# A change to a kernel

A Trainium2 kernel in raw Bass. Each change is traced through the code before it is run; then its result is given, and at the end why.

## The inputs

The reference program's inputs, by name, type and shape:

~~~text
x: float32 [4096, 128]
adj: float32 [4096, 4096]
L0_gnn_W_l: float32 [128, 128]
L0_gnn_W_r: float32 [128, 128]
L0_gnn_W_h: float32 [128, 128]
L0_gnn_W_g: float32 [128, 128]
L0_gnn_gamma: float32 [1]
L1_gnn_d_list: float32 [3, 4096]
L1_gnn_weight: float32 [128, 128]
L1_gnn_filt: float32 [3, 4096]
L1_gnn_bias: float32 [128]
~~~

## The kernel

This version passes the check below. Parts that the changes do not touch are left out, as marked.

~~~python
import concourse.bass as bass
from concourse import mybir
from contextlib import ExitStack
def preln_attention_graph_kernel(nc, x, adj, w_l, w_r, w_h, w_g, gamma, d_list, weight, filt, bias, out):
    f32, f32r = mybir.dt.float32, mybir.dt.float32r
    ALU, ACT, AX = mybir.AluOpType, mybir.ActivationFunctionType, mybir.AxisListType
    N, D = x.shape
    P = 128
    SQ = 32
    NQ = P // SQ
    TILES = N // P
    HALF = N // 2
    SEG = HALF // NQ
    HT = TILES // 2
    EPS = 1e-5
    ROWS = 512
    BLOCKS = ROWS // SQ
    CT = ROWS // P
    GC = HALF // ROWS
    UT = 2
    UNITS = HT // UT
    UE = UT * ROWS
    LU = 4
    LOADS = UNITS // LU
    NT, NH, NL = 4, 8, 4
    LOAD_INC = 16 * NQ
    POOL_E = 704
    POOL_E_SINGLE = 832
    WHOLE = (1, 5)
    RT = 4
    RG = HT // RT
    GROUPS = ((0, (0, 1), False),
# ... lines 33 to 37 left out
    DUAL = [[x[2] and j == len(x[1]) - 1 for j in range(len(x[1]))] for x in GROUPS]
    FIRST_VISIT = [GC * sum(len(x[1]) for x in GROUPS[:g]) for g in range(len(GROUPS))]
    QR = 256
    QCH = N // QR
    QT = QR // P
    SG = 1024
    SUNITS = QT * (N // SG)
    PK = 2
    PUNITS = TILES // PK
    NPT = 4
    HU = PUNITS // 2
    TURN_AHEAD, HI_AHEAD = 4, 2
    EXP_AT = (1, 2, 3, 4, 6, 8, 10, 12)
    SCORE_AT = (2, 4, 6, 8, 10, 12, 14, 15)
    EXPS = len(EXP_AT)
    ctx = ExitStack()
    with ctx:
        def sb(name, shape, dt=f32):
            return ctx.enter_context(nc.sbuf_tensor(name, shape, dt))
        def sem(name):
            return ctx.enter_context(nc.semaphore(name))
        stat_hi = sb("stat_hi", [P, TILES, D], f32r)
        stat_lo = sb("stat_lo", [P, TILES, D], f32r)
# ... lines 61 to 67 left out
        probT = split[:, p0:p0 + NPT * PK * 2 * QR].rearrange("p (n k h r) -> p n k h r", n=NPT, k=PK, h=2)
# ... lines 69 to 76 left out
        LE = LU * UE
# ... lines 78 to 81 left out
        xs = raw[:, 0:TILES * D].rearrange("p (t d) -> p t d", d=D)
# ... lines 83 to 88 left out
        ident = sb("ident", [P, P])
        whg = sb("whg", [P, D])
        w1_sb = whg
        g_hi = sb("g_hi", [P, D], f32r)
        g_lo = sb("g_lo", [P, D], f32r)
        bias_sb = sb("bias_sb", [P, CT, D])
        scale = sb("scale", [P, TILES])
        stats = sb("stats", [P, TILES, 6])
        mom = sb("mom", [P, 6, TILES])
# ... lines 98 to 109 left out
        turned_p = [t[:, :, :].rearrange("p t d -> p (t d)") for t in (hn, outb, bias_sb)] + [h2T[:, :]]
        WT = UT * len(WHOLE)
# ... lines 112 to 115 left out
        bank = [ctx.enter_context(nc.psum_tensor(f"bank{i}", [P, 2 * 512], f32)) for i in range(4)]
        sco_ps = [bank[0], bank[1]]
        pv_ps = [bank[2][:, 0:512], bank[2][:, 512:1024]]
        q_ps = bank[3][:, 0:QR]
        att_ps = bank[3][:, 512:512 + QT * D]
        one = [bank[i // 2][:, 512 * (i % 2):512 * (i % 2) + 512] for i in range(8)]
        acc_ps, dual_ps = bank[0], bank[1]
        row_ps, h2_ps, xw_ps = one[4], one[5], one[6]
        st_ps = [one[7], one[6]]
        x_in = sem("x_in"); resid_in = sem("resid_in"); w_in = sem("w_in")
        ident_set = sem("ident_set"); ident_ok = sem("ident_ok")
        dve_step = sem("dve_step")
        stats_ok = sem("stats_ok"); norm_ok = sem("norm_ok"); srow_ok = sem("srow_ok"); products_ok = sem("products_ok")
        key_hi_ok = sem("key_hi_ok")
        pe_setup = sem("pe_setup")
        var_ok = sem("var_ok"); std_ok = sem("std_ok")
        h_ok = sem("h_ok"); hT_ps = sem("hT_ps"); keyT_done = sem("keyT_done"); stat_done = sem("stat_done")
        q_raw = sem("q_raw"); q_split = sem("q_split"); qh_ok = sem("qh_ok")
        sco_raw = sem("sco_raw"); sco_out = sem("sco_out"); max_ok = sem("max_ok"); exp_ok = sem("exp_ok")
        p_moved = [sem(f"p_moved{i}") for i in range(2)]
        p_turned = sem("p_turned"); rsum_ok = sem("rsum_ok"); late_in = sem("late_in"); pT_hi_ok = sem("pT_hi_ok"); pT_ok = sem("pT_ok"); pv_unit = sem("pv_unit")
        bt_half_ok = sem("bt_half_ok"); bt_ok = sem("bt_ok"); att_raw = sem("att_raw"); att_ok = sem("att_ok")
        adj_loaded = [sem(f"adj_loaded{i}") for i in range(LOADS)]
        adj_turned = sem("adj_turned"); hi_ok = sem("hi_ok"); lo_dve = sem("lo_dve"); lo_pool = sem("lo_pool")
        unit_done = sem("unit_done")
        acc_out = sem("acc_out"); dual_out = sem("dual_out"); rows_raw = sem("rows_raw"); rows_ok = sem("rows_ok")
        var2_ok = sem("var2_ok"); std2_ok = sem("std2_ok"); hn_ok = sem("hn_ok")
# ... lines 143 to 154 left out
        def wait(eng, s, value):
            if isinstance(value, int) and value <= 0:
                return
            eng.wait_ge(s, value + 1 if any(s is x for xs_ in from_one.values() for x in xs_) else value)
        def passes(eng, chunk, flush):
            last = None
            for g in range(len(GROUPS)):
                chunk(g, 0, last)
                with eng.Fori(1, GC) as k:
                    chunk(g, k, (g, k - 1))
                last = (g, GC - 1)
            flush(last)
        def visit_number(g, k, j):
            return FIRST_VISIT[g] + len(GROUPS[g][1]) * k + j
        def is_whole(g, j, u):
            return u in WHOLE and not DUAL[g][j]
        def split_count(g, j, u):
            return 2 if u and is_whole(g, j, u - 1) else 1
        def ahead(before, plan, u):
            for pos, step in plan:
                if pos == u:
                    step()
        def at(c, size):
            return slice(c, c + size) if isinstance(c, int) else bass.ds(c, size)
        def stacked(t2d, b):
            return t2d[:, P * b:P * (b + 1)]
        def key_columns(kT, g):
            v = kT.rearrange("p (h q b s) -> p h b q s", h=2, q=NQ, s=SQ)
            return v[:, g // (HT // 4), 4 * (g % (HT // 4)):4 * (g % (HT // 4)) + 4]
        def stacked_rows(yh, q):
            return yh.rearrange("p (b q s) -> p q b s", q=NQ, s=SQ)[:, at(q, 1)].rearrange("p q b s -> p (q b) s")
        def tile_of(t3d, t):
            return t3d[:, t, :] if isinstance(t, int) else t3d[:, bass.ds(t, 1), :].rearrange("p a d -> p (a d)")
        W_LOADS = 4 + 1 + 2 * 2 * NQ
        LATE_LOADS = CT + 1
        MOVE_INC = 16 * NQ * NQ
        block = ctx.enter_context(nc.Block())
        @block.sync
        def _(sp):
            start_counts(sp, "sync")
            xq = x.rearrange("(h q b s) d -> h q s b d", h=2, q=NQ, s=SQ)
            for h in range(2):
                for q in range(NQ):
                    sp.dma_start(xs[SQ * q:SQ * (q + 1), HT * h:HT * (h + 1), :], xq[h, q]).then_inc(x_in, 16)
            for t, w in ((wl_sb, w_l), (wr_sb, w_r), (wh_sb, w_h), (wg_sb, w_g)):
                sp.dma_start(t, w[:, :]).then_inc(w_in, 16)
            sp.dma_start(gamma_sb[:, :], gamma[None, :].to_broadcast([P, 1])).then_inc(w_in, 16)
            for t, w in ((dl, d_list), (fl, filt)):
                for h in range(2):
                    for q in range(NQ):
                        sp.dma_start(t[HT * h:HT * (h + 1), :, SQ * q:SQ * (q + 1)],
                                     w.rearrange("j (h q b s) -> h q b j s", h=2, q=NQ, s=SQ)[h, q]).then_inc(w_in, 16)
            sp.dma_start(resid[:, :, :], x.rearrange("(t p) d -> p t d", p=P)).then_inc(resid_in, 16)
            def move(c, h):
                for i in range(2):
                    wait(sp, exp_ok, PUNITS * c + HU * (i + 1))
                    wait(sp, p_turned, PUNITS * c + HU * (i + 1))
                    for a in range(NQ):
                        for q in range(NQ):
                            src = scores[SQ * a:SQ * (a + 1), h, :, HALF * i + SEG * q:HALF * i + SEG * (q + 1)]
                            dst = moved[SQ * q:SQ * (q + 1), i].rearrange("s (t a w) -> s t a w", t=QT, a=NQ)
                            sp.dma_start(dst[:, :, a].bitcast(f32), src).then_inc(p_moved[i], 16)
            move(0, 0)
            move(1, 1)
            with sp.Fori(2, QCH - 1, 2) as c:
                move(c, 0)
                move(c + 1, 1)
            wait(sp, att_raw, QCH)
            sp.dma_start(w1_sb[:, :], weight[:, :]).then_inc(late_in, 16)
            wait(sp, pT_ok, PUNITS * QCH)
            for t in range(CT):
                sp.dma_start(bias_sb[:, t, :], bias[None, :].to_broadcast([P, D])).then_inc(late_in, 16)
            av = adj.rearrange("(c a r) (h q l w) -> q h c l r a w", a=BLOCKS, r=SQ, h=2, q=NQ, l=LOADS)
            def load(g, k, j, l, rows):
                cols = GROUPS[g][1]
                v = visit_number(g, k, j)
                if isinstance(v, int) and v == 0:
                    for i in range(2):
                        sp.wait_ge(p_moved[i], MOVE_INC * (QCH - 1 + l))
                else:
                    wait(sp, adj_turned, UNITS * v + LU * l - (LOADS - 1) * LU)
                dst = adj_in[l].rearrange("p (a w) -> p a w", a=BLOCKS)
                for q in reversed(range(NQ)):
                    src = av[q, cols[j], at(rows, 1), l]
                    sp.dma_start(dst[SQ * q:SQ * (q + 1)], src.rearrange("c r a w -> (c r) a w"))\
                      .then_inc(adj_loaded[l], 16)
            def chunk(g, k, after):
                rows = GC * GROUPS[g][0] + k
                if not isinstance(k, int):
                    rows = sp.snap(rows)
                for j in range(len(GROUPS[g][1])):
                    for l in range(LOADS):
                        load(g, k, j, l, rows)
            passes(sp, chunk, lambda after: None)
            wait(sp, stored, 16 * 2 * GC)
        @block.gpsimd
        def _(pool):
            nc.gpsimd.memset(eps_sb[:, :], EPS).then_inc(ident_ok, 1)
            nc.gpsimd.memset(ident[:, :], 0.0).then_inc(ident_set, 1)
            pool.wait_ge(ident_set, 1)
            nc.gpsimd.affine_select(out=ident[:, :], in_=ident[:, :], compare_op=ALU.not_equal, fill=1.0,
                                    base=0, pattern=[[-1, P]], channel_multiplier=1).then_inc(ident_ok, 1)
            def add_whole(dst, hi, lo, half):
                for w, u in enumerate(WHOLE):
                    t = HT * half + UT * u
                    nc.gpsimd.tensor_tensor(dst[half][:, UT * w:UT * (w + 1), :], hi[:, t:t + UT, :].bitcast(f32),
                                            lo[:, t:t + UT, :].bitcast(f32), ALU.add).then_inc(whole_ok, 1)
            def prob_low(c):
                for u in range(PUNITS):
                    wait(pool, pT_hi_ok, PUNITS * c + u + 1)
                    s = probT[:, u % NPT]
                    nc.gpsimd.tensor_tensor(s[:, :, 1, :], turned_p[u % NPT].rearrange("p (k r) -> p k r", k=PK),
                                            s[:, :, 0, :].bitcast(f32), ALU.subtract).then_inc(pT_ok, 1)
            prob_low(0)
            with pool.Fori(1, QCH) as c:
                prob_low(c)
            for i in range(2):
                pool.wait_ge(p_moved[i], MOVE_INC * QCH)
            add_whole(h_whole, stat_hi, stat_lo, 0)
            pool.wait_ge(pT_ok, PUNITS * QCH)
            add_whole(h_whole, stat_hi, stat_lo, 1)
            def chunk(g, k, after):
                for j in range(len(GROUPS[g][1])):
                    e = POOL_E if DUAL[g][j] else POOL_E_SINGLE
                    for u in range(UNITS):
                        if g == 2 and isinstance(k, int) and u == UNITS - 1:
                            pool.wait_ge(st_lo, 2 * RG)
                            add_whole(xw_whole, xw_hi, xw_lo, 0)
                        if is_whole(g, j, u):
                            continue
                        n = UNITS * visit_number(g, k, j) + u
                        wait(pool, hi_ok, n + 1)
                        wait(pool, unit_done, n - NL + 1)
                        nc.gpsimd.tensor_tensor(adj_lo[u % NL][:, 0:e], turned[u % NT][:, 0:e],
                                                adj_hi[u % NH][:, 0:e].bitcast(f32), ALU.subtract)\
                          .then_inc(lo_pool, split_count(g, j, u))
            passes(pool, chunk, lambda after: None)
        @block.vector
        def _(dve):
            start_counts(dve, "vector")
            count = [0]
            def link(ins):
                count[0] = count[0] + 1
                ins.then_inc(dve_step, 1)
                dve.wait_ge(dve_step, count[0])
            def mean_and_var(t0, t1):
                m = [mom[:, i, t0:t1] for i in range(6)]
                s = stats[:, t0:t1, :]
                link(nc.vector.tensor_tensor(m[0], s[:, :, 1], s[:, :, 4], ALU.add))
                link(nc.vector.tensor_tensor(m[1], s[:, :, 1], s[:, :, 4], ALU.subtract))
                link(nc.vector.tensor_tensor(m[3], s[:, :, 2], s[:, :, 5], ALU.add))
                link(nc.vector.tensor_scalar(m[2], m[0], 0.5, None, ALU.mult))
                link(nc.vector.scalar_tensor_tensor(m[4], m[1], 0.25, m[1], ALU.mult, ALU.mult))
                return nc.vector.scalar_tensor_tensor(m[5], m[3], 1.0 / D, m[4], ALU.mult, ALU.add)
            dve.wait_ge(x_in, 16 * 2 * NQ)
            with dve.Fori(0, TILES - 3, 4) as t0:
                for t in range(4):
                    nc.vector.bn_stats(tile_of(stats, t0 + t), tile_of(xs, t0 + t)).then_inc(stats_ok, 1)
            dve.wait_ge(stats_ok, TILES)
            mean_and_var(0, TILES).then_inc(var_ok, 1)
            dve.wait_ge(std_ok, 1)
            link(nc.vector.reciprocal(mom[:, 1, :], mom[:, 0, :]))
            with dve.Fori(0, TILES - 3, 4) as t0:
                for t in range(4):
                    nc.vector.tensor_scalar(tile_of(xs, t0 + t), tile_of(xs, t0 + t), mom[:, 2, at(t0 + t, 1)],
                                            mom[:, 1, at(t0 + t, 1)], ALU.subtract, ALU.mult).then_inc(norm_ok, 1)
            dve.wait_ge(norm_ok, TILES)
            G = TILES // 4
            for g in range(4):
                h = xs[:, G * g:G * (g + 1), :]
                nc.vector.tensor_scalar(h, h, 0.0, None, ALU.max).then_inc(h_ok, 1)
            for g in range(4):
                dve.wait_ge(stat_done, g + 1)
                last = nc.vector.tensor_tensor(stat_lo[:, G * g:G * (g + 1), :], xs[:, G * g:G * (g + 1), :],
                                               stat_hi[:, G * g:G * (g + 1), :].bitcast(f32), ALU.subtract)
            link(last)
            dve.wait_ge(w_in, 16 * W_LOADS)
            link(nc.vector.tensor_tensor(fl[:, :, :], dl[:, :, :], fl[:, :, :], ALU.mult))
            link(nc.vector.tensor_tensor(fl[:, :, :], fl[:, :, :], dl[:, :, :], ALU.mult))
            link(nc.vector.tensor_tensor(srow, fl[:, 0, :], fl[:, 1, :], ALU.add))
            nc.vector.tensor_tensor(srow, srow, fl[:, 2, :], ALU.add).then_inc(srow_ok, 1)
            dve.wait_ge(pe_setup, 1)
            nc.vector.tensor_copy(wT[:, :, :], one[0][:, 0:3 * D].rearrange("p (a d) -> p a d", a=3))\
              .then_inc(products_ok, 1)
            dve.wait_ge(pe_setup, 2)
            link(nc.vector.tensor_copy(g_hi[:, :], one[1][:, 0:D]))
            link(nc.vector.tensor_tensor(g_lo[:, :], one[1][:, 0:D], g_hi[:, :].bitcast(f32), ALU.subtract))
            link(nc.vector.tensor_copy(whg[:, :], one[1][:, D:2 * D]))
            nc.vector.tensor_copy(scale[:, :], one[1][:, 2 * D:2 * D + TILES]).then_inc(products_ok, 1)
            for g in range(TILES // 4):
                dve.wait_ge(key_hi_ok, g + 1)
                hi = key_columns(keyT_hi, g)
                lo = key_columns(keyT_lo, g)
                ps = one[2 + g % 2].rearrange("p (b q s) -> p b q s", b=4, q=NQ)
                nc.vector.tensor_tensor(lo, ps, hi.bitcast(f32), ALU.subtract).then_inc(keyT_done, 1)
            dve.wait_ge(resid_in, 16)
            def q_part(c):
                wait(dve, qh_ok, c + 1)
                nc.vector.tensor_tensor(q_lo, q_ps, q_hi.bitcast(f32), ALU.subtract).then_inc(q_split, 1)
            def score_move(c, h, u):
                t, g = u // (N // SG), u % (N // SG)
                if u == 0:
                    for i in range(2):
                        wait(dve, p_moved[i], MOVE_INC * (c - 1))
                wait(dve, sco_raw, SUNITS * c + u + 1)
                nc.vector.tensor_scalar(scores[:, h, t, SG * g:SG * (g + 1)], sco_ps[u % 2][:, :], -1.0, None,
                                        ALU.mult, ALU.min, accum_out=pmin[:, h, u:u + 1]).then_inc(sco_out, 1)
                if u == SUNITS - 1:
                    wait(dve, sco_out, SUNITS * (c + 1))
                    wait(dve, exp_ok, PUNITS * (c - 1))
                    nc.vector.tensor_reduce(nmax[:, h, :], pmin[:, h, :].rearrange("p (t g) -> p t g", t=QT),
                                            AX.X, ALU.min).then_inc(max_ok, 1)
            def prob_turn(c, u):
                i = u // HU
                if u % HU == 0:
                    wait(dve, p_moved[i], MOVE_INC * (c + 1))
                wait(dve, pT_ok, PUNITS * c + u - NPT + 1)
                src = moved[:, i].bitcast(f32).rearrange("p (a b s) -> p b a s", a=QT * NQ, s=SQ)
                nc.vector.transpose(turned_p[u % NPT].rearrange("p (k a s) -> p k a s", k=PK, s=SQ),
                                    src[:, PK * (u % HU):PK * (u % HU) + PK]).then_inc(p_turned, 1)
            def bt_part(c, h):
                wait(dve, bt_half_ok, c + 1)
                nc.vector.tensor_tensor(btT, pv_ps[h][:, 0:QR], bt_half, ALU.add).then_inc(bt_ok, 1)
            def coef_part(c, h, base):
                wait(dve, exp_ok, PUNITS * (c + 1))
                nc.vector.tensor_reduce(rsum[:, h, :], rpart[:, h, :].rearrange("p (i t g) -> p t i g", i=2, t=QT),
                                        AX.XY, ALU.add).then_inc(rsum_ok, 1)
                wait(dve, rsum_ok, c + 1)
                count[0] = base
                link(nc.vector.reciprocal(coef[:, h, :], rsum[:, h, :]))
                link(nc.vector.tensor_scalar(coef[:, h, :], coef[:, h, :], gamma_sb[:, 0:1], None, ALU.mult))
            def att_part(c, h):
                wait(dve, att_raw, c + 1)
                for t in range(QT):
                    r = tile_of(resid, QT * c + t)
                    last = nc.vector.scalar_tensor_tensor(r, att_ps[:, D * t:D * (t + 1)], coef[:, h, t:t + 1], r,
                                                          ALU.mult, ALU.add)
                last.then_inc(att_ok, 1)
            base0 = count[0]
            LINKS = 2
            def scores_alone(c):
                q_part(c)
                for u in range(SUNITS):
                    score_move(c, c % 2, u)
            def step(c, h, more_scores=True, more_probs=True, before=True):
                for u in range(PUNITS):
                    if u == 0:
                        coef_part(c, h, base0 + LINKS * c)
                    if u == 1 and more_scores:
                        q_part(c + 2)
                    if u == 2 and before:
                        bt_part(c - 1, 1 - h)
                    if u == 8 and before:
                        att_part(c - 1, 1 - h)
                    if u + TURN_AHEAD < PUNITS:
                        prob_turn(c, u + TURN_AHEAD)
                    elif more_probs:
                        prob_turn(c + 1, u + TURN_AHEAD - PUNITS)
                    if u in SCORE_AT and more_scores:
                        score_move(c + 2, h, SCORE_AT.index(u))
            scores_alone(0)
            scores_alone(1)
            for u in range(TURN_AHEAD):
                prob_turn(0, u)
            step(0, 0, before=False)
            with dve.Fori(1, QCH - 4, 2) as c:
                step(c, 1)
                step(c + 1, 0)
            step(QCH - 3, 1)
            step(QCH - 2, 0, more_scores=False)
            step(QCH - 1, 1, more_scores=False, more_probs=False)
            bt_part(QCH - 1, 1)
            att_part(QCH - 1, 1)
            dve.wait_ge(att_ok, QCH)
            def turn(v, u):
                n = UNITS * v + u
                l = u // LU
                if u % LU == 0:
                    wait(dve, adj_loaded[l], LOAD_INC * (v + 1))
                if u in WHOLE:
                    wait(dve, unit_done, n - NT + 1)
                else:
                    wait(dve, hi_ok, n - NT + 1)
                    wait(dve, lo_pool, n - NT + 1)
                    wait(dve, lo_dve, n - NT + 1)
                src = adj_in[l].rearrange("p (a b s) -> p b a s", a=BLOCKS, s=SQ)[:, UT * (u % LU):UT * (u % LU) + UT]
                dst = turned[u % NT].rearrange("p (b a s) -> p b a s", b=UT, s=SQ)
                nc.vector.transpose(dst, src).then_inc(adj_turned, 1)
# ... lines 443 to 450 left out
            LN_LINKS = 1 + 5 + 1
# ... lines 452 to 488 left out
            def restack(g, i):
                m = RG * g + i
                ps = st_ps[i % 2].rearrange("p (t d) -> p t d", t=RT)
                t0 = HT * GROUPS[g][0] + RT * i
                if g < 2:
                    dve.wait_ge(st_hi, m + 1)
                    nc.vector.tensor_tensor(xw_lo[:, t0:t0 + RT, :], ps, xw_hi[:, t0:t0 + RT, :].bitcast(f32),
                                            ALU.subtract).then_inc(st_lo, 1)
                else:
                    dve.wait_ge(st_raw, m + 1)
                    dve.wait_ge(st_lo, m)
                    for t in range(RT):
                        last = nc.vector.tensor_scalar(zrow[:, t, :], ps[:, t, :], scale[:, t0 + t:t0 + t + 1], None,
                                                       ALU.mult)
                    last.then_inc(z_ok, 1)
                    dve.wait_ge(st_hi, m + 1)
                    nc.vector.tensor_tensor(stat_lo[:, t0:t0 + RT, :], zrow[:, :, :],
                                            stat_hi[:, t0:t0 + RT, :].bitcast(f32), ALU.subtract).then_inc(st_lo, 1)
            def plan_of(after, g):
                if not after:
                    return []
                a, k = after
                first, second = {1: (4, 5), 2: (3, 3)}.get(g, (6, 8)) if a < g else (6, 8)
                plan = []
                if a < 2:
                    c = GC * a + k
                    plan = [(first, lambda: rows_first(c)), (second, lambda: rows_second(c))]
                elif a == 2:
                    plan = [(4, lambda: add_y(k))]
                elif a == 3:
                    plan = [(7, lambda: add_part(k))]
                else:
                    plan = [(6, lambda: rows_out(a, k))]
                if a < g and a < 4:
                    start, by = {0: (8, 1), 1: (3, 0), 2: (5, 1), 3: (6, 1)}[a]
                    plan += [(start + by * i, lambda i=i: restack(a, i)) for i in range(RG)]
                return plan
            turn(0, 0)
            def chunk(g, k, after):
                plan = plan_of(after, g)
                for j in range(len(GROUPS[g][1])):
                    v = visit_number(g, k, j)
                    for u in range(UNITS):
                        ahead(after, plan, UNITS * j + u)
                        if u < UNITS - 1:
                            turn(v, u + 1)
                        elif not (g == len(GROUPS) - 1 and isinstance(k, int) and k == GC - 1):
                            turn(v + 1, 0)
                        if not is_whole(g, j, u):
                            low(g, j, v, u)
            def flush(after):
                rows_out(*after)
            last = None
# ... lines 542 to 550 left out
        @block.scalar
        def _(act):
            start_counts(act, "scalar")
            act.wait_ge(ident_ok, 2)
            act.wait_ge(var_ok, 1)
            nc.scalar.activation(mom[:, 0, :], mom[:, 5, :], ACT.Sqrt, bias=eps_sb[:, 0:1]).then_inc(std_ok, 1)
            G = TILES // 4
            for g in range(4):
                act.wait_ge(h_ok, g + 1)
                nc.scalar.activation(stat_hi[:, G * g:G * (g + 1), :], xs[:, G * g:G * (g + 1), :],
                                     ACT.Copy).then_inc(stat_done, 1)
            for g in range(TILES // 4):
                act.wait_ge(hT_ps, g + 1)
                hi = key_columns(keyT_hi, g)
                ps = one[2 + g % 2].rearrange("p (b q s) -> p b q s", b=4, q=NQ)
                nc.scalar.activation(hi, ps, ACT.Copy).then_inc(key_hi_ok, 1)
            def q_part(c):
                wait(act, q_raw, c + 1)
                wait(act, sco_raw, SUNITS * c)
                nc.scalar.activation(q_hi, q_ps, ACT.Copy).then_inc(qh_ok, 1)
            def exp_piece(c, h, e):
# ... lines 572 to 574 left out
                if e == 0:
                    wait(act, rsum_ok, c - 1)
                nc.scalar.activation(s, s, ACT.Exp, bias=nmax[:, h, t:t + 1], scale=-1.0,
                                     accum_out=rpart[:, h, e:e + 1]).then_inc(exp_ok, PUNITS // EXPS)
            def prob_hi(c, u):
                n = PUNITS * c + u
                wait(act, p_turned, PUNITS + n + 1)
                wait(act, pv_unit, n - NPT + 1)
                nc.scalar.activation(probT[:, u % NPT][:, :, 0, :],
                                     turned_p[u % NPT].rearrange("p (k r) -> p k r", k=PK), ACT.Copy)\
                  .then_inc(pT_hi_ok, 1)
            def bt_part(c, h):
                wait(act, pv_unit, PUNITS * (c + 1))
                wait(act, bt_ok, c)
                nc.scalar.activation(bt_half, pv_ps[h][:, QR:2 * QR], ACT.Copy).then_inc(bt_half_ok, 1)
            def step(c, h, more_scores=True, more_probs=True, before=True):
                for u in range(PUNITS):
                    if u == 0 and more_scores:
                        q_part(c + 2)
                    if u == 1 and before:
                        bt_part(c - 1, 1 - h)
                    if u + HI_AHEAD < PUNITS:
                        prob_hi(c, u + HI_AHEAD)
                    elif more_probs:
                        prob_hi(c + 1, u + HI_AHEAD - PUNITS)
                    if more_probs and u in EXP_AT:
                        exp_piece(c + 1, 1 - h, EXP_AT.index(u))
# ... lines 602 to 661 left out
            def restack(g, i):
                m = RG * g + i
                half = GROUPS[g][0]
                t0 = HT * half + RT * i
                rows = st_ps[i % 2].rearrange("p (t d) -> p t d", t=RT) if g < 2 else zrow
                if g < 2:
                    act.wait_ge(st_raw, m + 1)
                else:
                    act.wait_ge(z_ok, m - 2 * RG + 1)
                for w, u in enumerate(WHOLE):
                    if UT * u // RT == i and g > 0:
                        t = UT * u - RT * i
                        nc.scalar.activation((xw_whole if g < 2 else z_whole)[half][:, UT * w:UT * (w + 1), :],
                                             rows[:, t:t + UT, :], ACT.Copy)
                if g < 2:
                    nc.scalar.activation(xw_hi[:, t0:t0 + RT, :], st_ps[i % 2].rearrange("p (t d) -> p t d", t=RT),
                                         ACT.Copy).then_inc(st_hi, 1)
                else:
                    nc.scalar.activation(stat_hi[:, t0:t0 + RT, :], zrow[:, :, :], ACT.Copy).then_inc(st_hi, 1)
            def plan_of(after, g):
# ... lines 682 to 701 left out
                return plan
            def chunk(g, k, after):
                plan = plan_of(after, g)
                for j in range(len(GROUPS[g][1])):
                    for u in range(UNITS):
                        ahead(after, plan, UNITS * j + u)
                        if is_whole(g, j, u):
                            continue
                        n = UNITS * visit_number(g, k, j) + u
                        wait(act, adj_turned, n + 1)
                        wait(act, unit_done, n - NH + 1)
                        nc.scalar.activation(adj_hi[u % NH], turned[u % NT], ACT.Copy)\
                          .then_inc(hi_ok, split_count(g, j, u))
            def flush(after):
                take(*after)
                store(*after)
            passes(act, chunk, flush)
        @block.tensor
        def _(pe):
            start_counts(pe, "tensor")
            mm, tr = nc.tensor.matmul, nc.tensor.transpose
            pe.wait_ge(ident_ok, 2)
            pe.wait_ge(w_in, 16 * W_LOADS)
            for i, w in enumerate((wl_sb, wr_sb, wh_sb)):
                last = tr(one[0][:, D * i:D * (i + 1)], w, ident[:, :])
            last.then_inc(pe_setup, 1)
            for g in range(TILES // 4):
                pe.wait_ge(h_ok, g // 2 + 1)
                wait(pe, keyT_done, g - 1)
                for b in range(4):
                    last = tr(one[2 + g % 2][:, P * b:P * (b + 1)], xs[:, 4 * g + b, :], ident[:, :])
                last.then_inc(hT_ps, 1)
                if g == 1:
                    pe.wait_ge(products_ok, 1)
                    pe.wait_ge(srow_ok, 1)
                    mm(one[1][:, 0:D], wT[:, 0, :], wT[:, 1, :], start=True, stop=True)
                    mm(one[1][:, D:2 * D], wT[:, 2, :], wg_sb, start=True, stop=True)
                    tr(one[1][:, 2 * D:2 * D + TILES], srow, ident[0:TILES, 0:TILES]).then_inc(pe_setup, 1)
            def queries(c):
                wait(pe, q_split, c)
# ... lines 742 to 753 left out
                        col = SG * g + 512 * j
                        last = mm(sco_ps[u % 2][:, 512 * j:512 * (j + 1)], a[:, P * t:P * (t + 1)],
                                  k[:, col:col + 512], start=s, stop=e)
                last.then_inc(sco_raw, 1)
            def prob_use(c, h, u):
                wait(pe, pT_ok, PUNITS * c + u + 1)
                if u == 0:
                    wait(pe, bt_ok, c - 1)
                for k in range(PK):
                    b = PK * u + k
                    s = probT[:, u % NPT, k]
                    both = s.rearrange("p h r -> p (h r)")
                    if b == 0:
                        mm(pv_ps[h], stat_hi[:, b, :], both, start=True, stop=False)
                        last = mm(pv_ps[h][:, 0:QR], stat_lo[:, b, :], s[:, 0, :], start=False, stop=False)
                    else:
                        mm(pv_ps[h][:, 0:QR], stat_lo[:, b, :], s[:, 0, :], start=False, stop=False)
                        last = mm(pv_ps[h], stat_hi[:, b, :], both, start=False, stop=b == TILES - 1)
                last.then_inc(pv_unit, 1)
            def att_rows(c):
                wait(pe, bt_ok, c + 1)
                wait(pe, att_ok, c)
                for t in range(QT):
                    last = mm(att_ps[:, D * t:D * (t + 1)], btT[:, P * t:P * (t + 1)], whg[:, :], start=True, stop=True)
                last.then_inc(att_raw, 1)
            pe.wait_ge(products_ok, 2)
            pe.wait_ge(keyT_done, TILES // 4)
            for c in range(2):
                queries(c)
                for u in range(SUNITS):
                    score_unit(c, u)
            queries(2)
            def step(c, h, more_scores=True, more_queries=True, before=True):
                for u in range(PUNITS):
                    if u == 6 and before:
                        att_rows(c - 1)
                    prob_use(c, h, u)
                    if u in SCORE_AT and more_scores:
                        score_unit(c + 2, SCORE_AT.index(u))
                if more_queries:
                    queries(c + 3)
            step(0, 0, before=False)
            with pe.Fori(1, QCH - 4, 2) as c:
                step(c, 1)
                step(c + 1, 0)
            step(QCH - 3, 1, more_queries=False)
            step(QCH - 2, 0, more_scores=False, more_queries=False)
            step(QCH - 1, 1, more_scores=False, more_queries=False)
            att_rows(QCH - 1)
            pe.wait_ge(late_in, 16 * LATE_LOADS)
            stats_of = ((stat_hi, stat_lo), (stat_hi, stat_lo), (xw_hi, xw_lo), (xw_hi, xw_lo),
                        (stat_hi, stat_lo), (stat_hi, stat_lo))
            whole_of = (h_whole, h_whole, xw_whole, xw_whole, z_whole, z_whole)
            whole_made = {(0, 0): 0, (0, 1): 2, (3, 0): 4}
            dual_stats_of = {1: (xw_hi, xw_lo), 3: (stat_hi, stat_lo)}
            def unit(g, k, j, u, acc, dual):
# ... lines 810 to 855 left out
            def norm_cols(c):
                wait(pe, hn_ok, c + 1)
                wait(pe, h2T_ok, c)
                for t in range(CT):
                    last = tr(h2_ps[:, P * t:P * (t + 1)], hn[:, t, :], ident[:, :])
                last.then_inc(h2_raw, 1)
            def times_weight(c):
                wait(pe, h2T_ok, c + 1)
                wait(pe, xw_out, c)
                mm(xw_ps, w1_sb[:, :], h2T[:, :], start=True, stop=True).then_inc(xw_raw, 1)
            def restack(g, i):
                m = RG * g + i
                if i == 0:
                    if g < 2:
                        wait(pe, xw_out, GC * (g + 1))
                    elif g == 2:
                        wait(pe, y_ok, GC)
                    else:
                        wait(pe, acc_out, 4 * GC)
                wait(pe, st_lo, m - 1)
                for t in range(RT):
                    last = tr(st_ps[i % 2][:, P * t:P * (t + 1)], stacked(xwT if g < 2 else yT, RT * i + t), ident[:, :])
                last.then_inc(st_raw, 1)
            def plan_of(after, g):
                if not after:
                    return []
                a, k = after
                c = GC * a + k
                plan = []
                if a < 2:
                    at_rows, at_norm, at_weight = {1: (2, 5, 6), 2: (0, 0, 0)}.get(g) if a < g else (3, 8, 11)
                    plan = [(at_rows, lambda: sum_rows(a, k)), (at_norm, lambda: norm_cols(c)),
                            (at_weight, lambda: times_weight(c))]
                elif a == 3:
                    plan = [(5, lambda: part_rows(k))]
                elif a > 3:
                    plan = [(4, lambda: sum_rows(a, k))]
                if a < g and a < 4:
                    start, by = {0: (7, 1), 1: (0, 0), 2: (4, 1), 3: (5, 1)}[a]
                    plan += [(start + by * i, lambda i=i: restack(a, i)) for i in range(RG)]
                    if a == 1:
                        plan += [(0, lambda: pe.wait_ge(st_lo, 2 * RG))]
                return plan
            def chunk(g, k, after):
                plan = plan_of(after, g)
                acc = acc_ps[:, at(512 * (k % 2), 512)]
                wait(pe, acc_out, GC * g + k - 1)
                for j in range(len(GROUPS[g][1])):
                    dual = None
                    if GROUPS[g][2] and j == 1:
                        dual = dual_ps[:, at(512 * (k % 2), 512)]
                        wait(pe, dual_out, GC * (g // 2) + k - 1)
                    for u in range(UNITS):
                        ahead(after, plan, UNITS * j + u)
                        unit(g, k, j, u, acc, dual)
            passes(pe, chunk, lambda after: sum_rows(*after))
_INS = ['x', 'adj', 'L0_gnn_W_l', 'L0_gnn_W_r', 'L0_gnn_W_h', 'L0_gnn_W_g', 'L0_gnn_gamma', 'L1_gnn_d_list',
        'L1_gnn_weight', 'L1_gnn_filt', 'L1_gnn_bias']
_OUTS = [((4096, 128), 'float32')]
def kernel(**inputs):
# ... lines 916 to 921 left out
    for name in _INS:
        a = _np.ascontiguousarray(inputs[name])
        arrays[f"in_{name}_dram"] = a
        args.append(nc.dram_tensor(f"in_{name}_dram", a.shape, _mybir.dt.from_np(a.dtype), kind="ExternalInput").ap())
    for i, (shape, dtype) in enumerate(_OUTS):
        dt = _mybir.dt.from_np(_np.dtype(dtype))
        args.append(nc.dram_tensor(f"out_{i}_dram", shape, dt, kind="ExternalOutput").ap())
# ... lines 929 to 932 left out
~~~

## The check

Each version is built for the chip and then run in the instruction-level simulator with its race detector on. The run must end, and the outputs must be finite and agree with the reference within bounds. A version can fail by a data race, a semaphore race, a deadlock, NaN or inf, wrong values, a read of memory that it has not written, or a refusal by the build. The simulator fills memory that was never written with NaN and refuses most reads of bytes that still belong to an earlier tile.

## Change 1, to the kernel above

~~~diff
--- before.py
+++ after.py
@@ -122,10 +122,10 @@
         acc_ps, dual_ps = bank[0], bank[1]
         row_ps, h2_ps, xw_ps = one[4], one[5], one[6]
         st_ps = [one[7], one[6]]
-        x_in = sem("x_in"); resid_in = sem("resid_in"); w_in = sem("w_in")
+        x_in = [sem(f"x_in{i}") for i in range(2)]; resid_in = sem("resid_in"); w_in = sem("w_in")
         ident_set = sem("ident_set"); ident_ok = sem("ident_ok")
         dve_step = sem("dve_step")
-        stats_ok = sem("stats_ok"); norm_ok = sem("norm_ok"); srow_ok = sem("srow_ok"); products_ok = sem("products_ok")
+        stats_ok = sem("stats_ok"); norm_ok = sem("norm_ok"); rstd_ok = sem("rstd_ok"); h_low = sem("h_low"); srow_ok = sem("srow_ok"); products_ok = sem("products_ok")
         key_hi_ok = sem("key_hi_ok")
         pe_setup = sem("pe_setup")
         var_ok = sem("var_ok"); std_ok = sem("std_ok")
@@ -133,7 +133,7 @@
         q_raw = sem("q_raw"); q_split = sem("q_split"); qh_ok = sem("qh_ok")
         sco_raw = sem("sco_raw"); sco_out = sem("sco_out"); max_ok = sem("max_ok"); exp_ok = sem("exp_ok")
         p_moved = [sem(f"p_moved{i}") for i in range(2)]
-        p_turned = sem("p_turned"); rsum_ok = sem("rsum_ok"); late_in = sem("late_in"); pT_hi_ok = sem("pT_hi_ok"); pT_ok = sem("pT_ok"); pv_unit = sem("pv_unit")
+        p_turned = sem("p_turned"); rsum_ok = sem("rsum_ok"); pT_dve = sem("pT_dve"); late_in = sem("late_in"); pT_hi_ok = sem("pT_hi_ok"); pT_ok = sem("pT_ok"); pv_unit = sem("pv_unit")
         bt_half_ok = sem("bt_half_ok"); bt_ok = sem("bt_ok"); att_raw = sem("att_raw"); att_ok = sem("att_ok")
         adj_loaded = [sem(f"adj_loaded{i}") for i in range(LOADS)]
         adj_turned = sem("adj_turned"); hi_ok = sem("hi_ok"); lo_dve = sem("lo_dve"); lo_pool = sem("lo_pool")
@@ -195,7 +195,7 @@
             xq = x.rearrange("(h q b s) d -> h q s b d", h=2, q=NQ, s=SQ)
             for h in range(2):
                 for q in range(NQ):
-                    sp.dma_start(xs[SQ * q:SQ * (q + 1), HT * h:HT * (h + 1), :], xq[h, q]).then_inc(x_in, 16)
+                    sp.dma_start(xs[SQ * q:SQ * (q + 1), HT * h:HT * (h + 1), :], xq[h, q]).then_inc(x_in[h], 16)
             for t, w in ((wl_sb, w_l), (wr_sb, w_r), (wh_sb, w_h), (wg_sb, w_g)):
                 sp.dma_start(t, w[:, :]).then_inc(w_in, 16)
             sp.dma_start(gamma_sb[:, :], gamma[None, :].to_broadcast([P, 1])).then_inc(w_in, 16)
@@ -214,16 +214,18 @@
                             src = scores[SQ * a:SQ * (a + 1), h, :, HALF * i + SEG * q:HALF * i + SEG * (q + 1)]
                             dst = moved[SQ * q:SQ * (q + 1), i].rearrange("s (t a w) -> s t a w", t=QT, a=NQ)
                             sp.dma_start(dst[:, :, a].bitcast(f32), src).then_inc(p_moved[i], 16)
+            def late_loads():
+                wait(sp, att_raw, QCH)
+                sp.dma_start(w1_sb[:, :], weight[:, :]).then_inc(late_in, 16)
+                sp.wait_ge(pT_ok, PUNITS * QCH)
+                sp.wait_ge(pT_dve, 2 * PUNITS)
+                for t in range(CT):
+                    sp.dma_start(bias_sb[:, t, :], bias[None, :].to_broadcast([P, D])).then_inc(late_in, 16)
             move(0, 0)
             move(1, 1)
             with sp.Fori(2, QCH - 1, 2) as c:
                 move(c, 0)
                 move(c + 1, 1)
-            wait(sp, att_raw, QCH)
-            sp.dma_start(w1_sb[:, :], weight[:, :]).then_inc(late_in, 16)
-            wait(sp, pT_ok, PUNITS * QCH)
-            for t in range(CT):
-                sp.dma_start(bias_sb[:, t, :], bias[None, :].to_broadcast([P, D])).then_inc(late_in, 16)
             av = adj.rearrange("(c a r) (h q l w) -> q h c l r a w", a=BLOCKS, r=SQ, h=2, q=NQ, l=LOADS)
             def load(g, k, j, l, rows):
                 cols = GROUPS[g][1]
@@ -245,6 +247,8 @@
                 for j in range(len(GROUPS[g][1])):
                     for l in range(LOADS):
                         load(g, k, j, l, rows)
+                    if not after and j == 0:
+                        late_loads()
             passes(sp, chunk, lambda after: None)
             wait(sp, stored, 16 * 2 * GC)
         @block.gpsimd
@@ -259,19 +263,23 @@
                     t = HT * half + UT * u
                     nc.gpsimd.tensor_tensor(dst[half][:, UT * w:UT * (w + 1), :], hi[:, t:t + UT, :].bitcast(f32),
                                             lo[:, t:t + UT, :].bitcast(f32), ALU.add).then_inc(whole_ok, 1)
-            def prob_low(c):
+            def prob_low(c, tiles):
                 for u in range(PUNITS):
                     wait(pool, pT_hi_ok, PUNITS * c + u + 1)
-                    s = probT[:, u % NPT]
-                    nc.gpsimd.tensor_tensor(s[:, :, 1, :], turned_p[u % NPT].rearrange("p (k r) -> p k r", k=PK),
+                    s = probT[:, u % NPT, 0:tiles]
+                    nc.gpsimd.tensor_tensor(s[:, :, 1, :],
+                                            turned_p[u % NPT].rearrange("p (k r) -> p k r", k=PK)[:, 0:tiles],
                                             s[:, :, 0, :].bitcast(f32), ALU.subtract).then_inc(pT_ok, 1)
-            prob_low(0)
-            with pool.Fori(1, QCH) as c:
-                prob_low(c)
+            prob_low(0, PK)
+            with pool.Fori(1, QCH - 2) as c:
+                prob_low(c, PK)
+            prob_low(QCH - 2, 1)
+            prob_low(QCH - 1, 1)
             for i in range(2):
                 pool.wait_ge(p_moved[i], MOVE_INC * QCH)
             add_whole(h_whole, stat_hi, stat_lo, 0)
             pool.wait_ge(pT_ok, PUNITS * QCH)
+            pool.wait_ge(pT_dve, 2 * PUNITS)
             add_whole(h_whole, stat_hi, stat_lo, 1)
             def chunk(g, k, after):
                 for j in range(len(GROUPS[g][1])):
@@ -306,28 +314,13 @@
                 link(nc.vector.tensor_scalar(m[2], m[0], 0.5, None, ALU.mult))
                 link(nc.vector.scalar_tensor_tensor(m[4], m[1], 0.25, m[1], ALU.mult, ALU.mult))
                 return nc.vector.scalar_tensor_tensor(m[5], m[3], 1.0 / D, m[4], ALU.mult, ALU.add)
-            dve.wait_ge(x_in, 16 * 2 * NQ)
-            with dve.Fori(0, TILES - 3, 4) as t0:
-                for t in range(4):
-                    nc.vector.bn_stats(tile_of(stats, t0 + t), tile_of(xs, t0 + t)).then_inc(stats_ok, 1)
+            for h in range(2):
+                dve.wait_ge(x_in[h], 16 * NQ)
+                with dve.Fori(HT * h, HT * (h + 1) - 7, 8) as t0:
+                    for t in range(8):
+                        nc.vector.bn_stats(tile_of(stats, t0 + t), tile_of(xs, t0 + t)).then_inc(stats_ok, 1)
             dve.wait_ge(stats_ok, TILES)
             mean_and_var(0, TILES).then_inc(var_ok, 1)
-            dve.wait_ge(std_ok, 1)
-            link(nc.vector.reciprocal(mom[:, 1, :], mom[:, 0, :]))
-            with dve.Fori(0, TILES - 3, 4) as t0:
-                for t in range(4):
-                    nc.vector.tensor_scalar(tile_of(xs, t0 + t), tile_of(xs, t0 + t), mom[:, 2, at(t0 + t, 1)],
-                                            mom[:, 1, at(t0 + t, 1)], ALU.subtract, ALU.mult).then_inc(norm_ok, 1)
-            dve.wait_ge(norm_ok, TILES)
-            G = TILES // 4
-            for g in range(4):
-                h = xs[:, G * g:G * (g + 1), :]
-                nc.vector.tensor_scalar(h, h, 0.0, None, ALU.max).then_inc(h_ok, 1)
-            for g in range(4):
-                dve.wait_ge(stat_done, g + 1)
-                last = nc.vector.tensor_tensor(stat_lo[:, G * g:G * (g + 1), :], xs[:, G * g:G * (g + 1), :],
-                                               stat_hi[:, G * g:G * (g + 1), :].bitcast(f32), ALU.subtract)
-            link(last)
             dve.wait_ge(w_in, 16 * W_LOADS)
             link(nc.vector.tensor_tensor(fl[:, :, :], dl[:, :, :], fl[:, :, :], ALU.mult))
             link(nc.vector.tensor_tensor(fl[:, :, :], fl[:, :, :], dl[:, :, :], ALU.mult))
@@ -336,6 +329,24 @@
             dve.wait_ge(pe_setup, 1)
             nc.vector.tensor_copy(wT[:, :, :], one[0][:, 0:3 * D].rearrange("p (a d) -> p a d", a=3))\
               .then_inc(products_ok, 1)
+            dve.wait_ge(std_ok, 1)
+            link(nc.vector.reciprocal(mom[:, 1, :], mom[:, 0, :]))
+            nc.vector.scalar_tensor_tensor(mom[:, 3, :], mom[:, 2, :], -1.0, mom[:, 1, :], ALU.mult, ALU.mult)\
+              .then_inc(rstd_ok, 1)
+            with dve.Fori(0, HT - 7, 8) as t0:
+                for t in range(8):
+                    nc.vector.tensor_scalar(tile_of(xs, t0 + t), tile_of(xs, t0 + t), mom[:, 2, at(t0 + t, 1)],
+                                            mom[:, 1, at(t0 + t, 1)], ALU.subtract, ALU.mult).then_inc(norm_ok, 1)
+            dve.wait_ge(norm_ok, HT)
+            G = TILES // 4
+            for g in range(2):
+                h = xs[:, G * g:G * (g + 1), :]
+                nc.vector.tensor_scalar(h, h, 0.0, None, ALU.max).then_inc(h_ok, 1)
+            for g in range(4):
+                dve.wait_ge(stat_done, g + 1)
+                last = nc.vector.tensor_tensor(stat_lo[:, G * g:G * (g + 1), :], xs[:, G * g:G * (g + 1), :],
+                                               stat_hi[:, G * g:G * (g + 1), :].bitcast(f32), ALU.subtract)
+            link(last)
             dve.wait_ge(pe_setup, 2)
             link(nc.vector.tensor_copy(g_hi[:, :], one[1][:, 0:D]))
             link(nc.vector.tensor_tensor(g_lo[:, :], one[1][:, 0:D], g_hi[:, :].bitcast(f32), ALU.subtract))
@@ -345,7 +356,7 @@
                 dve.wait_ge(key_hi_ok, g + 1)
                 hi = key_columns(keyT_hi, g)
                 lo = key_columns(keyT_lo, g)
-                ps = one[2 + g % 2].rearrange("p (b q s) -> p b q s", b=4, q=NQ)
+                ps = one[2 + g % 4].rearrange("p (b q s) -> p b q s", b=4, q=NQ)
                 nc.vector.tensor_tensor(lo, ps, hi.bitcast(f32), ALU.subtract).then_inc(keyT_done, 1)
             dve.wait_ge(resid_in, 16)
             def q_part(c):
@@ -369,9 +380,16 @@
                 if u % HU == 0:
                     wait(dve, p_moved[i], MOVE_INC * (c + 1))
                 wait(dve, pT_ok, PUNITS * c + u - NPT + 1)
+                if isinstance(c, int) and c >= QCH - 2:
+                    wait(dve, pT_dve, PUNITS * (c - (QCH - 2)) + u - NPT + 1)
                 src = moved[:, i].bitcast(f32).rearrange("p (a b s) -> p b a s", a=QT * NQ, s=SQ)
                 nc.vector.transpose(turned_p[u % NPT].rearrange("p (k a s) -> p k a s", k=PK, s=SQ),
                                     src[:, PK * (u % HU):PK * (u % HU) + PK]).then_inc(p_turned, 1)
+            def prob_low(c, u):
+                wait(dve, pT_hi_ok, PUNITS * c + u + 1)
+                s = probT[:, u % NPT, 1]
+                nc.vector.tensor_tensor(s[:, 1, :], turned_p[u % NPT][:, QR:2 * QR], s[:, 0, :].bitcast(f32),
+                                        ALU.subtract).then_inc(pT_dve, 1)
             def bt_part(c, h):
                 wait(dve, bt_half_ok, c + 1)
                 nc.vector.tensor_tensor(btT, pv_ps[h][:, 0:QR], bt_half, ALU.add).then_inc(bt_ok, 1)
@@ -410,6 +428,13 @@
                         prob_turn(c, u + TURN_AHEAD)
                     elif more_probs:
                         prob_turn(c + 1, u + TURN_AHEAD - PUNITS)
+                    if not more_scores:
+                        if u == 0 and more_probs:
+                            prob_low(c, 0)
+                        if u + 1 < PUNITS:
+                            prob_low(c, u + 1)
+                        elif more_probs:
+                            prob_low(c + 1, 0)
                     if u in SCORE_AT and more_scores:
                         score_move(c + 2, h, SCORE_AT.index(u))
             scores_alone(0)
@@ -423,9 +448,10 @@
             step(QCH - 3, 1)
             step(QCH - 2, 0, more_scores=False)
             step(QCH - 1, 1, more_scores=False, more_probs=False)
-            bt_part(QCH - 1, 1)
-            att_part(QCH - 1, 1)
-            dve.wait_ge(att_ok, QCH)
+            def end_of_attention():
+                bt_part(QCH - 1, 1)
+                att_part(QCH - 1, 1)
+                dve.wait_ge(att_ok, QCH)
             def turn(v, u):
                 n = UNITS * v + u
                 l = u // LU
@@ -524,6 +550,7 @@
                     plan += [(start + by * i, lambda i=i: restack(a, i)) for i in range(RG)]
                 return plan
             turn(0, 0)
+            end_of_attention()
             def chunk(g, k, after):
                 plan = plan_of(after, g)
                 for j in range(len(GROUPS[g][1])):
@@ -554,15 +581,23 @@
             act.wait_ge(ident_ok, 2)
             act.wait_ge(var_ok, 1)
             nc.scalar.activation(mom[:, 0, :], mom[:, 5, :], ACT.Sqrt, bias=eps_sb[:, 0:1]).then_inc(std_ok, 1)
+            act.wait_ge(rstd_ok, 1)
+            with act.Fori(HT, TILES - 7, 8) as t0:
+                for t in range(8):
+                    nc.scalar.activation(tile_of(xs, t0 + t), tile_of(xs, t0 + t), ACT.Relu,
+                                         scale=mom[:, 1, at(t0 + t, 1)], bias=mom[:, 3, at(t0 + t, 1)])\
+                      .then_inc(h_low, 1)
+            act.wait_ge(h_low, HT)
             G = TILES // 4
             for g in range(4):
-                act.wait_ge(h_ok, g + 1)
+                if g < 2:
+                    act.wait_ge(h_ok, g + 1)
                 nc.scalar.activation(stat_hi[:, G * g:G * (g + 1), :], xs[:, G * g:G * (g + 1), :],
                                      ACT.Copy).then_inc(stat_done, 1)
             for g in range(TILES // 4):
                 act.wait_ge(hT_ps, g + 1)
                 hi = key_columns(keyT_hi, g)
-                ps = one[2 + g % 2].rearrange("p (b q s) -> p b q s", b=4, q=NQ)
+                ps = one[2 + g % 4].rearrange("p (b q s) -> p b q s", b=4, q=NQ)
                 nc.scalar.activation(hi, ps, ACT.Copy).then_inc(key_hi_ok, 1)
             def q_part(c):
                 wait(act, q_raw, c + 1)
@@ -726,10 +761,13 @@
                 last = tr(one[0][:, D * i:D * (i + 1)], w, ident[:, :])
             last.then_inc(pe_setup, 1)
             for g in range(TILES // 4):
-                pe.wait_ge(h_ok, g // 2 + 1)
-                wait(pe, keyT_done, g - 1)
+                if g < TILES // 8:
+                    pe.wait_ge(h_ok, g // 2 + 1)
+                else:
+                    pe.wait_ge(h_low, HT)
+                wait(pe, keyT_done, g - 3)
                 for b in range(4):
-                    last = tr(one[2 + g % 2][:, P * b:P * (b + 1)], xs[:, 4 * g + b, :], ident[:, :])
+                    last = tr(one[2 + g % 4][:, P * b:P * (b + 1)], xs[:, 4 * g + b, :], ident[:, :])
                 last.then_inc(hT_ps, 1)
                 if g == 1:
                     pe.wait_ge(products_ok, 1)
@@ -757,6 +795,8 @@
                 last.then_inc(sco_raw, 1)
             def prob_use(c, h, u):
                 wait(pe, pT_ok, PUNITS * c + u + 1)
+                if isinstance(c, int) and c >= QCH - 2:
+                    wait(pe, pT_dve, PUNITS * (c - (QCH - 2)) + u + 1)
                 if u == 0:
                     wait(pe, bt_ok, c - 1)
                 for k in range(PK):
@@ -800,7 +840,6 @@
             step(QCH - 2, 0, more_scores=False, more_queries=False)
             step(QCH - 1, 1, more_scores=False, more_queries=False)
             att_rows(QCH - 1)
-            pe.wait_ge(late_in, 16 * LATE_LOADS)
             stats_of = ((stat_hi, stat_lo), (stat_hi, stat_lo), (xw_hi, xw_lo), (xw_hi, xw_lo),
                         (stat_hi, stat_lo), (stat_hi, stat_lo))
             whole_of = (h_whole, h_whole, xw_whole, xw_whole, z_whole, z_whole)
@@ -860,6 +899,8 @@
                     last = tr(h2_ps[:, P * t:P * (t + 1)], hn[:, t, :], ident[:, :])
                 last.then_inc(h2_raw, 1)
             def times_weight(c):
+                if isinstance(c, int) and c == 0:
+                    pe.wait_ge(late_in, 16 * LATE_LOADS)
                 wait(pe, h2T_ok, c + 1)
                 wait(pe, xw_out, c)
                 mm(xw_ps, w1_sb[:, :], h2T[:, :], start=True, stop=True).then_inc(xw_raw, 1)
~~~

### Trace

1. Hunks in order, with constants N=4096, TILES=32, HT=16, UNITS=8, LOADS=2, QCH=16, PUNITS=16, NPT=4, TURN_AHEAD=4.
- `x_in` becomes two semaphores; `rstd_ok`, `h_low`, `pT_dve` are new.
- sync: each input DMA increments `x_in[h]`; `late_loads` (w1_sb, bias_sb) moves behind the first adjacency loads and gains a `pT_dve` wait.
- gpsimd: `prob_low` takes `tiles`; for c=14 and c=15 it covers only k=0 of each `probT` slot. A `pT_dve` wait comes before the second `add_whole`.
- vector: statistics per half; weight work moved forward; normalisation of tiles 0..15 only; `mom[:, 3]` receives -mean*rstd.
- vector and scalar: key PSUM from `one[2 + g % 4]`.
- vector: `prob_turn` waits on `pT_dve` for c>=14; a new `prob_low` writes k=1; its calls go into `step`; `end_of_attention` follows `turn(0, 0)`.
- scalar: Relu normalises tiles 16..31, incrementing `h_low`.
- tensor: `h_low` wait, four key banks, `pT_dve` wait in `prob_use`, `late_in` wait moved into `times_weight(0)`.

2. Do the input counts meet? For each h, four DMAs add 16 each, so 64, which equals `16 * NQ`. The loops `Fori(HT*h, HT*(h+1) - 7, 8)` run t0=0,8 then 16,24, giving 32 `stats_ok` increments. `dve.wait_ge(stats_ok, TILES)` closes it.

3. Could the scalar engine's in-place Relu meet an unfinished reader or an unwritten operand? It waits `rstd_ok` 1. Vector increments that after `link` completed `mom[:, 1]`, and the increment rides on the write of `mom[:, 3]`. The old reader of `mom[:, 3]`, the variance instruction, completed at `var_ok`, which precedes `std_ok` on ScalarE. `bn_stats` reads of xs finished at `stats_ok` 32. The Trainium skill states that ACTIVATE computes func(scale*in+bias) with per-partition pointers allowed, so relu(x*rstd - mean*rstd) is the normalised value. Tiles 0..15 belong to VectorE and 16..31 to ScalarE, so the two writers do not overlap.

4. Who orders later readers of those tiles? ScalarE reaches h_low=16 from t0=16,24, eight each, and waits for it before its copies. PE uses `h_ok` g//2+1 for g=0..3 (tiles 0..15) and `h_low` 16 for g=4..7. VectorE reads xs tiles 16..31 only after `stat_done` 3 and 4, which follow ScalarE's own `h_low` wait. Closed by those three waits.

5. Does the earlier weight work form a cycle? PE makes three transposes after `w_in` and `ident_ok`, then increments `pe_setup`; neither needs `h_ok`. VectorE waits `pe_setup` 1, copies wT and gives `products_ok` 1. It then waits `std_ok`, which ScalarE gives from `var_ok`, already issued. PE at g=1 finds `products_ok` 1 and `srow_ok` done and gives `pe_setup` 2, which VectorE reaches after its `stat_lo` work. No cycle here.

6. Is a key bank overwritten early? Group g=4 reuses `one[2]` of g=0, and `wait(pe, keyT_done, g - 3)` asks for 1, the completed VectorE subtract of g=0. That subtract itself follows ScalarE's `key_hi_ok`. Group 7 asks for 4, the reader of `one[5]` from group 3. The slots are separate banks, so the collision the skill warns of is kept apart by the same wait.

7. Does `pT_dve` reach 32? `step(14)` calls `prob_low(14,0)` at u=0, `prob_low(14,1..15)` at u=0..14, and `prob_low(15,0)` at u=15: 17 calls. `step(15)` calls `prob_low(15,1..15)`: 15 calls. The total is 32 = `2 * PUNITS` by count. The order of those calls against the new waits is still open.

8. Can each wait on `pT_dve` in VectorE's own stream be met by an increment issued earlier in that stream?
- `step(13, 1)` has more_scores true, so it issues no `prob_low`. At u=12..15 it calls `prob_turn(14, 0..3)`. The new wait values are 0+u-4+1 = -3, -2, -1, 0, and `wait` returns on values <= 0.
- `step(14, 0, more_scores=False)` at u=0 first runs `coef_part(14, 0, ...)`. There are no queries; bt_part comes at u=2. Then `u + TURN_AHEAD < PUNITS` is 4 < 16, so `prob_turn(c, u + TURN_AHEAD)` is `prob_turn(14, 4)`.
- In it `isinstance(c, int) and c >= QCH - 2` holds for 14. The wait is `PUNITS * (14 - 14) + 4 - 4 + 1` = 1.
- The first increment of `pT_dve` is in `prob_low(14, 0)`, whose call stands below, in `if not more_scores: if u == 0 and more_probs: prob_low(c, 0)`.
So the vector stream reads: wait pT_dve>=1, transpose into `turned_p[0]`, and only then the subtract that makes pT_dve 1.

9. Can another engine supply that 1? The only printed `.then_inc(pT_dve, 1)` is in VectorE's `prob_low`. GpSimd's `prob_low` increments `pT_ok`. `start_counts` and `from_one` are not fully printed, but the diff leaves them alone, and `pT_dve` is created only here. If an unseen line did start it from one, `wait` would add one to the value and require 2.

10. Could VectorE reach the subtract past the wait? The skill describes its queue as strict FIFO, and the wait is in VectorE's instruction stream ahead of the subtract. The wait also expresses a real dependence: `prob_turn(14, 4)` overwrites `turned_p[0]`, whose second half `prob_low(14, 0)` still has to read. Nothing releases it.

11. What happens to the others? PE in `prob_use(14, 0, 0)` waits `pT_dve` 1, so it stops. ScalarE can go on with the already turned units, then waits `p_turned`. GpSimd waits `pT_hi_ok`. Sync stops as later moves, adjacency loads or `late_loads` need VectorE or PE. The stop is complete and does not depend on timing.

12. Do the later hunks alter that? `end_of_attention` after `turn(0, 0)` and the postponed `late_in` wait both lie after step 14 in their streams, so they are not reached. Sync's `late_loads` under `not after and j == 0` runs once, for the first chunk, and is likewise behind. The GpSimd slice `probT[:, u % NPT, 0:tiles]` with tiles=1 has matching shapes on all three operands, so the builder has nothing to object to there. The alias lines of raw and split are left out and are not guessed at.

13. Weighing: the setup changes of steps 2 to 6 close on printed waits. The self-wait of step 8 is certain on every schedule: at chunk 14, unit 4, VectorE waits for an increment it issues later itself. No earlier race was found in the printed lines. The forecast is a hang in the second-last attention chunk.

Verdict before the run: it deadlocks (chance of passing: 2 in 100).

### Result

The version deadlocked.

~~~text
DeadlockException: Deadlock detected!
simulate(): machine quiescent with 20 timeline(s) still parked — deadlock:
  core 0 I-1017: parked on SemWait { wait: SyncWait { sync_type: semaphore, id: 134, ant_name: Some("pT_hi_ok"), wait_mode: sem_ge_imm, wait_value: Some(229), wait_reg: None }, receive_overhead_ns: 35 }
  core 0 I-209: parked on SemWait { wait: SyncWait { sync_type: semaphore, id: 127, ant_name: Some("exp_ok"), wait_mode: sem_ge_reg, wait_value: None, wait_reg: Some("SP_tmp_206") }, receive_overhead_ns: 0 }
  core 0 I-2713: parked on SemWait { wait: SyncWait { sync_type: semaphore, id: 132, ant_name: Some("pT_dve"), wait_mode: sem_ge_imm, wait_value: Some(1), wait_reg: None }, receive_overhead_ns: 7 }
[cut]
~~~

## Trying a fix

Step 8 found it: `I-2713`, parked on `pT_dve` 1, is `prob_turn(14, 4)`; `pT_hi_ok` 229 is unit 4's consequence; the list is cut. `prob_low(14, 0)` must go first. Step 12 missed `times_weight`: `c` is never integer 0, so `late_in` is never awaited; that guard goes too.

~~~diff
--- before.py
+++ after.py
@@ -425,4 +425,6 @@
                     if u == 8 and before:
                         att_part(c - 1, 1 - h)
+                    if u == 0 and more_probs and not more_scores:
+                        prob_low(c, 0)
                     if u + TURN_AHEAD < PUNITS:
                         prob_turn(c, u + TURN_AHEAD)
@@ -430,6 +432,4 @@
                         prob_turn(c + 1, u + TURN_AHEAD - PUNITS)
                     if not more_scores:
-                        if u == 0 and more_probs:
-                            prob_low(c, 0)
                         if u + 1 < PUNITS:
                             prob_low(c, u + 1)
@@ -900,6 +900,5 @@
                 last.then_inc(h2_raw, 1)
             def times_weight(c):
-                if isinstance(c, int) and c == 0:
-                    pe.wait_ge(late_in, 16 * LATE_LOADS)
+                pe.wait_ge(late_in, 16 * LATE_LOADS)
                 wait(pe, h2T_ok, c + 1)
                 wait(pe, xw_out, c)
~~~

With subtract 0 first, each `prob_turn` of chunks 14 and 15 waits for a subtract issued earlier, and the total stays 32. The `late_in` wait now stands in every `times_weight`; `late_loads` needs only `att_raw`, `pT_ok` and `pT_dve`, so no cycle follows. The risk is `turn(0, 0)` and the adjacency loads before the end of attention, whose buffer aliases are left out. A pass is likely. Chance of passing: 80 in 100.

The patched version passed the check.

The run confirms the simulator's pass, not a chip's; the patched version was not run on one. The new order cures the hang and keeps the change. "`late_in` is never awaited" guesses at left-out lines: the printed calls of `times_weight` reach no integer 0, but another wait may stand unprinted. That hunk, tested by no run alone, is unproven and may add order. "is `prob_turn(14, 4)`" is only likely: PE's `prob_use(14, 0, 0)` asks for 1 too. "each `prob_turn` of chunks 14 and 15" is too wide: units 0 to 3 of chunk 14 wait for no subtract of VectorE. "needs only" leaves out sync's own order: `late_loads` also stands behind the moves and the first two calls of `load`, whose printed waits are on `exp_ok`, `p_turned` and `p_moved`. None of these needs a `times_weight`, so they close no cycle either.

## Why change 1 failed

The deciding rule is from the code: a wait whose only increment stands later in its own stream is never met. In the kernel before the change the subtract was GpSimd's, counted by `pT_ok`, so the transpose waited on another engine. The Trainium skill's page on hangs lists an unsatisfiable set of semaphore waits as a cause, and its PSUM page gives VectorE's queue as strict FIFO, so a chip would be expected to hang too; that was not run.

The trace in hindsight. Step 8 decided the case, and step 10 closed it with the in-order queue. Step 9 left `start_counts` and `from_one` open; the immediate wait value of 1 shows that `pT_dve` is not offset. Step 11 is borne out by the parked `pT_hi_ok` wait, and a parked `exp_ok` wait on an SP register fits sync stopping in its moves.

Steps 1 and 12 take the postponed `late_in` wait as emitted. In the printed calls its guard is never true: `passes` hands over a loop register, `k - 1`, or the integer `GC - 1`, so `c`, which is `GC * a + k` with `a` 0 or 1, is a register expression, 3 or 7. Whether that leaves a race depends on left-out lines, and no run shows one. The pass of the patched version shows no fault from the unprinted aliases in the simulator.

To carry over. When part of a job moves from another engine onto the engine that also waits for it, and no other engine raises the count, check for each wait of that stream that the increments it needs are issued earlier in the same stream; a matching total does not show this.
